# A change to a kernel

A Trainium2 kernel in raw Bass. Each change is traced through the code before it is run; then its result is given, and at the end why.

## The inputs

From the reference program:

~~~python
kernel_name = 'mk_adj_preln_d1_adj_r2_1c3452'
~~~

The reference program's inputs, by name, type and shape:

~~~text
x: float32 [2048, 256]
adj: int32 [2048, 2048]
nodemask: int32 [2048]
L0_gnn_h_target: float32 [2048, 256]
L0_gnn_ln1_scale: float32 [256]
L0_gnn_ln1_bias: float32 [256]
L0_gnn_Wq: float32 [256, 256]
L0_gnn_bq: float32 [256]
L0_gnn_Wk: float32 [256, 256]
L0_gnn_bk: float32 [256]
L0_gnn_Wv: float32 [256, 256]
L0_gnn_bv: float32 [256]
L0_gnn_Wo: float32 [256, 256]
L0_gnn_bo: float32 [256]
L0_gnn_ln2_scale: float32 [256]
L0_gnn_ln2_bias: float32 [256]
L0_gnn_W1: float32 [256, 1024]
L0_gnn_W2: float32 [1024, 256]
~~~

## The kernel

This version passes the check below. Parts that the changes do not touch are left out, as marked.

~~~python
from contextlib import ExitStack
import concourse.bass as bass
from concourse import mybir
F32 = mybir.dt.float32
F32R = mybir.dt.float32r
BF16 = mybir.dt.bfloat16
I32 = mybir.dt.int32
ACT = mybir.ActivationFunctionType
ALU = mybir.AluOpType
AX_X = mybir.AxisListType.X
P = 128
HEADS = 8
HD = 32
EPS = 1e-5
SAFE = 60.0
MASKED = -(2.0 ** 100)
# ... lines 17 to 23 stand in the diff
                    ln2_scale, ln2_bias, W1, W2, out):
    S, D = x.shape
    FF = W1.shape[1]
    NCH = S // CHUNK
    ST = S // P
    DC = D // P
    FC = FF // P
    GROUPS = D // P
    PER = P // HD
    PAIRS = PER // 2
    UG = ST * PAIRS
    UNITS = GROUPS * UG
    AUX = 3 * HD
    KROWS = AUX + 2
    QSCALE = float(HD) ** -0.5
    STACKS = 16 * 3 * PER
# ... lines 40 to 46 stand in the diff
    def add_index(g, i, pair):
        return g * OPS + max(ADDED.index(i) - 1, 0) * PAIRS + pair
    x_rows = x.rearrange("(n p) d -> p n d", p=P)
    ht_rows = h_target.rearrange("(n p) d -> p n d", p=P)
# ... lines 51 to 57 left out
    with ExitStack() as ctx:
        def sb(name, shape, dt, scope=ctx):
            return scope.enter_context(nc.sbuf_tensor(name, shape, dt))
        def sem(name):
# ... lines 62 to 68 stand in the diff
        zeros = ident[0:2, P - ZROW:P]
        ones = sb("ones", [P, HD], F32)
        headsum = sb("headsum", [P, P], BF16)
        gamma1 = sb("gamma1", [P, DC], F32)
# ... lines 73 to 75 left out
        qbias = sb("qbias", [P, GROUPS], F32)
# ... lines 77 to 83 left out
        nmax = sb("nmax", [P, GROUPS], F32)
        bound = sb("bound", [P, 1], F32)
        bound1 = sb("bound1", [1, 1], F32)
# ... lines 87 to 89 left out
        att = ctx.enter_context(ExitStack())
        kst = sb("kst", [P, HEADS, S], F32R, att)
        V = sb("V", [P, ST, D], F32, att)
        early = att.enter_context(ExitStack())
# ... lines 94 to 106 left out
        rows = sb("rows", [P, TILES, D], F32, att)
        with ExitStack() as parts:
            late_hi = sb("late_hi", [P, DC, CHUNK], F32R, parts)
            late_lo = sb("late_lo", [P, DC, CHUNK], F32R, parts)
        proj = sb("proj", [P, GROUPS, CHUNK], F32, att)
# ... lines 112 to 116 left out
        with ExitStack() as early2:
# ... lines 118 to 122 left out
            vsum = sb("vsum", [P, D], F32, early2)
# ... lines 124 to 133 left out
        squares_late = turned_full.bitcast(BF16).rearrange("p d t -> p (d t)")[:, 0:GROUPS * CHUNK].rearrange(
            "p (g t) -> p g t", g=GROUPS)
        squares_early = evac[:].bitcast(BF16).rearrange("p (g t) -> p g t", g=GROUPS)
# ... lines 137 to 190 left out
        vsum_ready = sem("vsum_ready")
# ... lines 192 to 208 left out
        last_k_lo = sem("last_k_lo")
        first_q_lo = sem("first_q_lo")
        k_stacked = [sem("k_stacked_even"), sem("k_stacked_odd")]
        v_projected = sem("v_projected")
        v_ready = sem("v_ready")
        k_norms = sem("k_norms")
# ... lines 215 to 218 left out
        turned = sem("turned")
        affine_out = sem("affine_out")
        hi_ready = sem("hi_ready")
        lo_ready = sem("lo_ready")
        projected = sem("projected")
        proj_out = sem("proj_out")
# ... lines 225 to 229 left out
        norms = sem("norms")
        norm_max = sem("norm_max")
        bound_col = sem("bound_col")
        bound_row = sem("bound_row")
        flag_ready = sem("flag_ready")
# ... lines 235 to 249 left out
        masked = sem("masked")
# ... lines 251 to 287 left out
        gate = {n: sem(f"gate_{n}") for n in ("sp", "pool", "dve", "pe")}
# ... lines 289 to 340 left out
        def stack_keys_lo(queue, c, signal):
            queue.wait_ge(k_split_lo, c + 1)
            for j in range(PER):
                queue.dma_start(kst[HD:2 * HD, j::PER, c * CHUNK:(c + 1) * CHUNK].bitcast(F32),
                                KBUF[c % 2][0][HD * j:HD * j + HD, :, :]).then_inc(signal, 16)
# ... lines 346 to 353 left out
        def _(sp):
# ... lines 355 to 357 left out
            def turn_mask(c, t, par):
                after(adj_in, 16 * (c * TILES + t + 1))
                if isinstance(c, int) and c == 0:
                    dst = mask_flat[:, 0:ST, t * P:(t + 1) * P]
                else:
                    dst = mask_flat[:, bass.ds(par * ST, ST), t * P:(t + 1) * P]
# ... lines 364 to 367 left out
            def stack_queries(c):
                after(split_hi, c + 1)
                base = HEADS if isinstance(c, int) else sp.snap(qpart(c))
                for part in range(3):
# ... lines 372 to 375 left out
                    for j in range(PER):
                        src = proj if part == 2 else proj_hi
# ... lines 378 to 383 left out
            def no_shift(c, base):
                heads = slice(base, base + HEADS) if isinstance(c, int) else bass.ds(base, HEADS)
                dst = qst_flat[AUX:KROWS, heads, :].bitcast(F32).rearrange("r h t -> r (h t)")
# ... lines 387 to 389 left out
            def load_flag():
                return sp.value_load(flag[0:1, 0:1], min_val=0, max_val=1)
            def find_maximum(c, general):
                with sp.If(general):
                    after(stacked, STACKS * (c + 1))
                    after(norms, c + 1)
                    for k in range(HEADS // 2):
                        if k > 1:
                            after(max_masked, (c * HEADS // 2 + k - 1) * TILES * PAIRS * 2)
                        sp.dma_start(qcopy[k % 2][0:AUX],
                                     qst_flat[0:AUX, bass.ds(qpart(c) + 2 * k, 2), :].bitcast(F32)
                                     ).then_inc(q_copied[k % 2], 16)
                    after(max_split, 2 * c + 2)
                    after(q_zeroed, 16 * (c + 1))
                    for t in range(TILES):
                        for part in range(2):
                            sp.dma_start(
                                qst_flat[AUX + part:AUX + part + 1, bass.ds(qpart(c), HEADS),
                                         t * P:(t + 1) * P].bitcast(F32),
                                mrow[t * HEADS:(t + 1) * HEADS, part, :].bitcast(F32)).then_inc(max_stacked, 16)
                with sp.Else():
                    for k in range(2):
                        sp.sem_inc(q_copied[k], 16 * (HEADS // 4))
                    sp.sem_inc(max_stacked, 16 * 2 * TILES)
# ... lines 414 to 454 left out
            sp.sem_inc(k_stacked[(NCH - 1) % 2], 16 * PER)
            sp.wait_ge(first_q_lo, 16 * PER)
            sp.sem_inc(stacked, 16 * PER)
            sp.sem_inc(saved, 32)
            sp.wait_ge(flag_ready, 2)
            general = load_flag()
            sp.sem_inc(flag_read, 1)
            find_maximum(0, general)
            def front(c):
                after(norms, c)
                after(max_turned, c)
                sp.dma_start(rows[:], ht_rows[:, of_chunk(c), :]).then_inc(rows_in, 16)
# ... lines 467 to 475 left out
            with sp.Fori(0, NCH - 1) as c:
# ... lines 477 to 480 left out
                sp.sem_inc(flag_read, 1)
# ... lines 482 to 484 left out
            sp.wait_ge(stacked, STACKS * NCH)
            sp.wait_ge(max_stacked, 16 * 2 * TILES * NCH)
            sp.wait_ge(norms, NCH)
            sp.wait_ge(ht_kept, 16 * NCH)
            sp.wait_ge(mask_turned, 16 * TILES * NCH)
            sp.wait_ge(scored, c * UNITS + 1)
            sp.wait_ge(masked, c * UNITS + SLOTS + 1)
# ... lines 492 to 507 left out
            sp.wait_ge(scored, NCH * UNITS)
            load_mix(0)
            load_targets(0)
            for dst, src in ((gamma1_row, ln1_scale), (beta1_row, ln1_bias), (obias, bo), (gamma2, ln2_scale),
                             (beta2, ln2_bias)):
                sp.dma_start(dst[:], row_vector(src)).then_inc(v3_in, 16)
            with nc.allow_non_contiguous_dma(reason="columns of small vectors"):
                for dst, src in ((gamma2_col, ln2_scale), (beta2_col, ln2_bias)):
                    sp.dma_start(dst[:], column(src)).then_inc(v3_in, 16)
            save_context(c, 1)
            sp.wait_ge(used, NCH * UNITS + RING)
            sp.wait_ge(closed, NCH * GROUPS + 1)
            sp.sem_inc(stage3, 1)
# ... lines 521 to 546 left out
        def _(pool):
            def after(semaphore, value):
                pool.wait_ge(semaphore, value)
                pool.sem_inc(gate["pool"], 1)
            def load_adj(c, t, first=False):
                if not first:
# ... lines 553 to 555 left out
            load_adj(0, 0, first=True)
            pool.dma_start(node_row[:], nodemask.rearrange("(o s) -> o s", o=1).to_broadcast([P, S])
                           ).then_inc(nodes_in, 16)
            nc.gpsimd.memset(ident[:], 0.0).then_inc(pool_made, 1)
            nc.gpsimd.memset(ones[:], 1.0).then_inc(pool_made, 1)
            nc.gpsimd.memset(headsum[:], 0.0).then_inc(pool_made, 1)
            pool.wait_ge(pool_made, 3)
            nc.gpsimd.affine_select(out=ident[:], in_=ident[:], compare_op=ALU.not_equal, fill=1.0, base=0,
                                    pattern=[[-1, P]], channel_multiplier=1).then_inc(pool_made, 1)
            for j in range(PER):
                pool.wait_ge(pool_made, 4 + j)
                nc.gpsimd.memset(headsum[HD * j:HD * j + HD, HD * j:HD * j + HD], 1.0).then_inc(pool_made, 1)
            pool.wait_ge(pool_made, 4 + PER)
            nc.gpsimd.memset(kst[AUX:KROWS].bitcast(F32), 1.0).then_inc(keys_oned, 1)
            pool.wait_ge(keys_oned, 1)
            pool.wait_ge(consts, 1)
            for c in range(NCH):
                wide, (hi, lo) = WIDE[c % 2], RT[c % 2]
                pool.wait_ge(k_affine, DC * (c + 1))
                nc.gpsimd.tensor_tensor(wide, wide, node_row[:, None, c * CHUNK:(c + 1) * CHUNK].to_broadcast(
                    [P, DC, CHUNK]), ALU.mult).then_inc(k_masked, 1)
                pool.wait_ge(k_hi, c + 1)
                if c >= 2:
                    pool.wait_ge(v_projected, c - 1)
# ... lines 580 to 586 stand in the diff
            def queries_lo(c):
                pool.wait_ge(squared, c + 1)
                pool.wait_ge(split_hi, c + 1)
                nc.gpsimd.tensor_tensor(proj[:].bitcast(F32R), proj[:], proj_hi[:], ALU.subtract
                                        ).then_inc(split_lo, 1)
            def find_maximum(c, general):
                with pool.If(general):
                    for k in range(HEADS // 2):
                        for t in range(TILES):
                            if k or t:
                                after(max_masked, ((c * HEADS // 2 + k) * TILES + t) * 2 * 2)
                            pool.dma_start(adj_raw[:], adj_rows[bass.ds(c * TILES + t, 1)].rearrange(
                                "o p s -> (o p) s")).then_inc(max_adj_in, 16)
                    after(max_masked, (c + 1) * TILES * 2 * HEADS)
                with pool.Else():
# ... lines 602 to 607 stand in the diff
                pool.dma_start(qst_flat[2 * HD:3 * HD, HEADS + j:2 * HEADS:PER, :].bitcast(F32),
                               proj[HD * j:HD * j + HD, :, :]).then_inc(first_q_lo, 16)
            pool.wait_ge(flag_ready, 2)
            general = pool.value_load(flag[0:1, 0:1], min_val=0, max_val=1)
            pool.sem_inc(flag_read, 1)
            after(mask_turned, 16 * TILES)
            find_maximum(0, general)
            def add_up(c, g, i, pair):
                def at(tile):
                    return probs[:, ((g * ST + tile) * PAIRS + pair) % RING]
                k = c * ADDS + add_index(g, i, pair)
                pool.wait_ge(exped, c * UNITS + (g * ST + i) * PAIRS + pair + 1)
                if i == ADDED[1]:
                    after(closed, c * GROUPS + g + 1)
                    nc.gpsimd.tensor_tensor(psum2[:, pair], at(ADDED[0]), at(i), ALU.add).then_inc(added, 1)
                else:
                    after(added, k - PAIRS + 1 + 1)
                    nc.gpsimd.tensor_tensor(psum2[:, pair], psum2[:, pair], at(i), ALU.add).then_inc(added, 1)
            def chunk(c, last):
                todo = {
                    (0, 1): lambda: load_adj(c + 1, 0), (0, 6): lambda: load_adj(c + 1, 1),
                    (0, 11): lambda: turned_lo(c + 1, late_hi[:], late_lo[:]), (0, 13): lambda: load_adj(c + 1, 2),
                    (1, 1): lambda: queries_lo(c + 1), (1, 3): lambda: load_adj(c + 1, 3)}
                if last:
                    todo = {(0, 6): lambda: weight_lo(0), (0, 11): lambda: weight_lo(1), (1, 11): lambda: weight_lo(2)}
                for g in range(GROUPS):
                    for i in ADDED[1:]:
                        for pair in range(PAIRS):
                            add_up(c, g, i, pair)
                        if (g, i) in todo:
                            todo[g, i]()
            def weight_lo(k):
                dst, src, hi = ((wo_lo, wo_raw[:], wo_hi), (w1_lo, w1_raw[:], w1_hi), (w2_lo, w2_raw, w2_hi))[k]
                pool.wait_ge(w3_hi, k + 1)
                nc.gpsimd.tensor_tensor(dst[:], src, hi[:].bitcast(F32), ALU.subtract).then_inc(w3_lo, 1)
            pool.sem_inc(added, 1)
            with pool.Fori(0, NCH - 1) as c:
                chunk(c, False)
                after(flag_ready, 2 * (c + 1) + 2)
                general = pool.value_load(flag[0:1, 0:1], min_val=0, max_val=1)
                pool.sem_inc(flag_read, 1)
                after(mask_turned, 16 * TILES * (c + 2))
                find_maximum(c + 1, general)
# ... lines 651 to 653 left out
            def make_residual(c, first=False):
# ... lines 655 to 660 left out
            def finish_y(c, first=False):
# ... lines 662 to 675 left out
                nc.gpsimd.tensor_tensor(xy[:], xr[:], y[:], ALU.add).then_inc(xy_ready, 1)
            nc.gpsimd.tensor_tensor(beta1_row[:], beta1_row[:], obias[:], ALU.add).then_inc(residual, 1)
# ... lines 678 to 684 left out
        def _(act):
            for half in range(2):
                act.wait_ge(norm_a, (half + 1) * (stat_steps(HALF) + 1))
                for t in range(half * HALF, (half + 1) * HALF):
                    nc.scalar.activation(xs[:, t, :], xs[:, t, :], ACT.Relu, bias=shift_s[:, t, :],
                                         scale=rstd_s[:, 0, t, :]).then_inc(rectified, 1)
                if half == 0:
                    act.wait_ge(params_in, 16 * 9)
                    nc.scalar.mul(qbias[:], qbias_in[:], QSCALE).then_inc(w_hi_ready, 1)
                    for i, dst in enumerate((wk_hi, wv_hi, wq_hi)):
                        nc.scalar.copy(dst[:], w_raw[:, i]).then_inc(w_hi_ready, 1)
            def affine(dst, src, signal):
                for d in range(DC):
                    nc.scalar.activation(dst[:, d, :], src[:, d, :], ACT.Identity, bias=beta1[:, d:d + 1],
                                         scale=gamma1[:, d:d + 1]).then_inc(signal, 1)
            def source_out(c):
                whole, hi = KBUF[c % 2]
                act.wait_ge(k_projected, c + 1)
                if c >= 2:
                    act.wait_ge(k_stacked[c % 2], STACKS * (c // 2))
                for g in range(GROUPS):
                    nc.scalar.activation(whole[:, g, :], slot[1][:, g, :], ACT.Identity, bias=kbias[:, g:g + 1]
                                         ).then_inc(k_out, 1)
                act.wait_ge(k_out, GROUPS * (c + 1))
                if c:
                    act.wait_ge(k_norms, c)
                nc.scalar.activation(squares_early, whole[:], ACT.Square).then_inc(k_squared, 1)
                nc.scalar.copy(hi[:].bitcast(F32R), whole[:]).then_inc(k_split_hi, 1)
            for c in range(NCH):
# ... lines 714 to 716 left out
                affine(WIDE[c % 2], slot[0], k_affine)
# ... lines 718 to 723 left out
            def queries_affine(c, src, hi, first=False):
                act.wait_ge(turned, c + 1)
                if first:
                    act.wait_ge(k_lo, NCH - 1)
                    act.wait_ge(v_projected, NCH - 1)
                else:
                    act.wait_ge(ht_kept, 16 * (c + 1))
                    act.wait_ge(stacked, STACKS * c)
                    act.wait_ge(max_stacked, 16 * 2 * TILES * c)
# ... lines 733 to 745 stand in the diff
                nc.scalar.activation(squares_late, proj[:], ACT.Square).then_inc(squared, 1)
# ... lines 747 to 753 stand in the diff
            act.wait_ge(vmean_ready, 1)
            act.sem_inc(evacuated, 2)
            def evacuate(c, g, b):
                G = c * GROUPS + g
# ... lines 758 to 760 left out
            START = AHEAD + 2
            def exponentials(c, u):
                act.wait_ge(masked, c * UNITS + u + 1 + SLOTS)
                r = probs[:, u % RING]
                nc.scalar.activation(r, r, ACT.Exp).then_inc(exped, 1)
            def weight_hi(k):
                dst, src = ((wo_hi, wo_raw[:]), (w1_hi, w1_raw[:]), (w2_hi, w2_raw))[k]
                act.wait_ge(w3_in, 32 if k < 2 else 48)
                nc.scalar.copy(dst[:], src).then_inc(w3_hi, 1)
# ... lines 770 to 776 stand in the diff
                    todo[(g + 1) * UG + AHEAD - 2] = lambda g=g: evacuate(c, g, 0)
                    todo[(g + 1) * UG + AHEAD + 1] = lambda g=g: evacuate(c, g, 1)
                for u in range(START, UNITS + START):
                    if u in todo:
                        todo[u]()
                    if u < UNITS:
                        exponentials(c, u)
                    elif not last:
                        exponentials(n, u - UNITS)
# ... lines 786 to 793 left out
            def turned_y(c):
                act.wait_ge(y_turned, c + 1)
                for d in range(DC):
                    nc.scalar.activation(yT[:, d, :], side[:, d, :], ACT.Identity, bias=beta2_col[:, d:d + 1],
                                         scale=gamma2_col[:, d:d + 1]).then_inc(y_affine, 1)
                act.wait_ge(y_affine, DC * (c + 1))
                nc.scalar.copy(yT_hi[:], yT[:]).then_inc(y_hi, 1)
            def gelu(c, first=False):
                for f in range(FC):
                    act.wait_ge(ff1, c * FC + f + 1)
                    if not (first and f < 2):
                        act.wait_ge(g_split, c * FC + f - 1)
                    h = slot[f % 2][:, f // 2 % 2, :]
# ... lines 807 to 811 left out
            gelu(0, first=True)
# ... lines 813 to 819 left out
        def _(dve):
            nc.vector.memset(kmax[:], 0.0).then_inc(k_norm_max, 1)
            MADE = 1
            def first_norm(half):
# ... lines 824 to 827 left out
                nc.vector.scalar_tensor_tensor(out=shift_s[:, ts], in0=moments_s[:, 0, ts, 0:1], scalar=-1.0,
                                               in1=rstd_s[:, 0, ts], op0=ALU.mult, op1=ALU.mult).then_inc(norm_a, 1)
# ... lines 830 to 836 left out
            def target_norm(src, c):
                dve.wait_ge(rows_in, 16 * (c + 1))
                layer_stats(dve, src, stats, moments, rstd[:], TILES, norm_t, c * LN_STEPS)
# ... lines 840 to 850 left out
            dve.sem_inc(consts, 1)
            dve.wait_ge(w_hi_ready, 4)
            for i, (dst, hi) in enumerate(((wk_lo, wk_hi), (wv_lo, wv_hi), (wq_lo, wq_hi))):
                nc.vector.tensor_tensor(dst[:], w_raw[:, i], hi[:].bitcast(F32), ALU.subtract).then_inc(w_lo_ready, 1)
# ... lines 855 to 857 left out
            def test_mask(c, t):
                dve.wait_ge(mask_turned, 16 * (c * TILES + t + 1))
                if isinstance(c, int) and c == 0:
                    m = mask_flat[:, 0:ST, t * P:(t + 1) * P]
                else:
                    m = mask_flat[:, bass.ds((c % 2) * ST, ST), t * P:(t + 1) * P]
                nc.vector.tensor_scalar(m, m, 0.0, None, ALU.is_equal).then_inc(mask_tested, 1)
            for c in range(NCH):
                dve.wait_ge(v_projected, c + 1)
                nc.vector.tensor_tensor(V[:, c * TILES:(c + 1) * TILES, :], acc4,
                                        vbias[:, None, :].to_broadcast([P, TILES, D]), ALU.add).then_inc(v_ready, 1)
# ... lines 869 to 871 left out
                nc.vector.tensor_tensor(whole[:].bitcast(F32R), whole[:], hi[:], ALU.subtract).then_inc(k_split_lo, 1)
                dve.wait_ge(k_norms, c + 1)
                dve.wait_ge(k_norm_max, MADE + 2 * c)
                nc.vector.tensor_reduce(nmax[:], side[:], AX_X, ALU.max).then_inc(k_norm_max, 1)
# ... lines 876 to 894 stand in the diff
                nc.vector.tensor_scalar(flag[:], bound1[:], SAFE * SAFE, None, ALU.is_gt).then_inc(flag_ready, 1)
            def load_flag(c):
                dve.wait_ge(flag_ready, 2 * c + 2)
                dve.sem_inc(gate["dve"], 1)
                general = dve.value_load(flag[0:1, 0:1], min_val=0, max_val=1)
                dve.sem_inc(flag_read, 1)
                return general
            def find_maximum(c, general):
                with dve.If(general):
                    dve.wait_ge(stacked, STACKS * (c + 1))
                    n = 0
                    for k in range(HEADS // 2):
                        for t in range(TILES):
                            dve.wait_ge(max_adj_in, 16 * ((c * HEADS // 2 + k) * TILES + t + 1))
                            nc.vector.tensor_scalar(adj_raw[:], adj_raw[:], 0.0, None, ALU.is_equal
                                                    ).then_inc(max_tested, 1)
                            dve.wait_ge(max_tested, (c * HEADS // 2 + k) * TILES + t + 1)
                            for h in (2 * k, 2 * k + 1):
                                for half in range(2):
                                    step = c * TILES * HEADS * 2 + n
                                    dve.wait_ge(max_scored, step + 1)
                                    if n:
                                        dve.wait_ge(max_taken, step)
                                    nc.vector.scalar_tensor_tensor(
                                        out=proj[:].rearrange("p a t -> p (a t)"),
                                        in0=adj_raw[:, half * 2 * CHUNK:(half + 1) * 2 * CHUNK], scalar=MASKED,
                                        in1=side[:].rearrange("p a t -> p (a t)"), op0=ALU.mult,
                                        op1=ALU.add).then_inc(max_masked, 1)
                                    dve.wait_ge(max_masked, step + 1)
                                    nc.vector.tensor_reduce(mpart[:, t * HEADS + h, half:half + 1],
                                                            proj[:].rearrange("p a t -> p (a t)"), AX_X, ALU.max
                                                            ).then_inc(max_taken, 1)
                                    n += 1
                    dve.wait_ge(max_taken, (c + 1) * TILES * HEADS * 2)
                    nc.vector.tensor_reduce(mcol[:], mpart[:], AX_X, ALU.max).then_inc(max_col, 1)
                    dve.wait_ge(max_turned, c + 1)
                    nc.vector.tensor_scalar(mneg, side[0:TILES * HEADS, 0, 0:P], -1.0, None, ALU.mult
                                            ).then_inc(max_col, 1)
                    dve.wait_ge(max_col, 2 * c + 2)
                    nc.vector.tensor_copy(mrow[:, 0, :], mneg).then_inc(max_split, 1)
                    dve.wait_ge(max_split, 2 * c + 1)
                    nc.vector.tensor_tensor(mrow[:, 1, :], mneg, mrow[:, 0, :].bitcast(F32), ALU.subtract
                                            ).then_inc(max_split, 1)
                with dve.Else():
                    dve.sem_inc(max_tested, TILES * HEADS // 2)
                    dve.sem_inc(max_masked, TILES * HEADS * 2)
# ... lines 941 to 948 stand in the diff
            def invert(part):
                at = places(part)
                base = INV * part
                dve.wait_ge(sums_in, 16 * (part + 1))
                nc.vector.tensor_scalar(no_edge[:, at], sums[:, at], 0.0, None, ALU.is_equal).then_inc(inverted, 1)
                dve.wait_ge(inverted, base + 1)
                nc.vector.tensor_tensor(sums[:, at], sums[:, at], no_edge[:, at], ALU.add).then_inc(inverted, 1)
                dve.wait_ge(inverted, base + 2)
                nc.vector.reciprocal(sums[:, at], sums[:, at]).then_inc(inverted, 1)
                dve.wait_ge(inverted, base + 3)
                nc.vector.scalar_tensor_tensor(out=sums[:, at], in0=no_edge[:, at], scalar=1.0, in1=sums[:, at],
                                               op0=ALU.is_lt, op1=ALU.mult).then_inc(inverted, 1)
            def ring_free(c, u):
                if u >= RING:
                    return c * UNITS + u - RING + 1
                before = u + (UNITS - 1 - u) // RING * RING
                return c * UNITS + before + 1 - UNITS
            def chunk(c, last):
                n = c + 1
                flagged = []
# ... lines 969 to 976 stand in the diff
                        todo[u]()
                    i = u % UG // PAIRS
                    if u == 0:
                        dve.wait_ge(mask_tested, TILES * (c + 1))
                    dve.wait_ge(scored, c * UNITS + u + 1)
                    dve.wait_ge(used, ring_free(c, u) + RING)
                    k = [add_index(g, j, pr) + 1 for g in range(GROUPS) for j in ADDED for pr in range(PAIRS)
                         if (g * ST + j) * PAIRS + pr <= u - RING]
# ... lines 985 to 991 stand in the diff
            with dve.Fori(0, NCH - 1) as c:
                chunk(c, False)
            chunk(NCH - 1, True)
            def divide(c):
                dve.wait_ge(mix_in, 48 * (c + 1))
                for g in range(GROUPS):
                    nc.vector.tensor_scalar(mean_part[:, g, :], dT[:, g, :], 0.0, vmean[:, g:g + 1],
                                            ALU.is_equal, ALU.mult).then_inc(divided, 1)
                nc.vector.tensor_tensor(cT[:], cT[:], dT[:], ALU.mult).then_inc(divided, 1)
                dve.wait_ge(divided, 4 * c + 3)
                nc.vector.tensor_tensor(cT[:], cT[:], mean_part[:], ALU.add).then_inc(divided, 1)
                dve.wait_ge(c_hi, c + 1)
                nc.vector.tensor_tensor(cT_lo[:], cT[:], cT_hi[:].bitcast(F32), ALU.subtract).then_inc(c_lo, 1)
            def mix(c, first=False):
                dve.wait_ge(attended, c + 1)
                dve.wait_ge(residual, 2 * c + 3)
                if not first:
                    dve.wait_ge(xy_ready, c)
                    dve.wait_ge(y_turned, c)
                nc.vector.tensor_tensor(y[:], side4, ht[:], ALU.add).then_inc(mixed, 1)
# ... lines 1012 to 1022 left out
            def finish(c, first=False):
                dve.wait_ge(ff2, c + 1)
                dve.wait_ge(xy_ready, c + 1)
                if not first:
                    dve.wait_ge(stored, 16 * c)
                for t in range(TILES):
                    node = nodes[:, t:t + 1] if first else nodes[:, bass.ds(c * TILES + t, 1)]
                    nc.vector.scalar_tensor_tensor(out=result[:, t, :], in0=acc4[:, t, :], scalar=node,
                                                   in1=xy[:, t, :], op0=ALU.mult, op1=ALU.add).then_inc(summed, 1)
# ... lines 1032 to 1034 left out
            mix(0, first=True)
# ... lines 1036 to 1040 left out
            finish(0, first=True)
# ... lines 1042 to 1050 left out
        def _(pe):
            def turn(dst, src, t0, signal):
                for t in range(TILES):
                    for d in range(DC):
                        mm = pe.transpose(dst[:, d, t * P:(t + 1) * P], src[:, t0 + t, d * P:(d + 1) * P], ident[:])
                mm.then_inc(signal, 1)
            def project(dst, w_hi, w_lo, hi, lo, signal, groups):
                for g in groups:
                    for d in range(DC):
                        out_cols = slice(g * P, (g + 1) * P)
# ... lines 1061 to 1069 stand in the diff
                pe.wait_ge(norm_b, half * (stat_steps(HALF) + HALF) + stat_steps(HALF)
                           + (c + 1) * TILES - half * HALF)
                if c:
                    pe.wait_ge(k_affine, DC * c)
                turn(slot[0], xs, c * TILES, k_turned)
            def turn_target(c, src, dst):
                pe.wait_ge(norm_t, (c + 1) * LN_STEPS)
                turn(dst, src, 0, turned)
# ... lines 1078 to 1089 stand in the diff
            for c in range(NCH):
                hi, lo = RT[c % 2]
                if c + 1 < NCH:
                    turn_source(c + 1)
                else:
                    pe.wait_ge(k_affine, DC * NCH)
                    turn_target(0, rows_first, slot[0])
# ... lines 1097 to 1099 left out
                project(slot[1], wk_hi, wk_lo, hi, lo, k_projected, range(GROUPS))
                if c:
                    pe.wait_ge(v_ready, c)
                for t in range(TILES):
                    for d in range(DC):
                        ts = slice(t * P, (t + 1) * P)
                        mm = three(pe.matmul, acc4[:, t, :], hi[:, d, ts], lo[:, d, ts],
                                   wv_hi[:, d, :], wv_lo[:, d, :], d == 0, d == DC - 1)
                mm.then_inc(v_projected, 1)
                if c + 1 == NCH:
                    for g in range(GROUPS):
                        project_target(0, *RT[0], slot[0], g)
# ... lines 1112 to 1125 stand in the diff
                pe.wait_ge(flag_ready, 2 * c + 2)
                pe.sem_inc(gate["pe"], 1)
                general = pe.value_load(flag[0:1, 0:1], min_val=0, max_val=1)
                pe.sem_inc(flag_read, 1)
# ... lines 1130 to 1135 stand in the diff
                        for t in range(TILES):
                            for h in range(2):
                                for half in range(2):
                                    if n:
                                        pe.wait_ge(max_masked, c * TILES * HEADS * 2 + n)
                                    for b in range(2):
                                        s0 = (2 * half + b) * CHUNK
                                        mm = pe.matmul(side[:, b, :], qcopy[k % 2][0:AUX, h, t * P:(t + 1) * P],
                                                       kst[0:AUX, 2 * k + h, s0:s0 + CHUNK].bitcast(F32),
                                                       start=True, stop=True)
                                    mm.then_inc(max_scored, 1)
                                    n += 1
                    pe.wait_ge(max_col, 2 * c + 1)
                    pe.transpose(side[0:TILES * HEADS, 0, 0:P], mcol[:], ident[:]).then_inc(max_turned, 1)
                with pe.Else():
                    pe.sem_inc(max_scored, TILES * HEADS * 2)
# ... lines 1152 to 1163 stand in the diff
            def context(c, g, i):
                u = (g * ST + i) * PAIRS
                pe.wait_ge(exped, c * UNITS + u + PAIRS)
                if i == 0:
                    pe.wait_ge(evacuated, 2 * (c * GROUPS + g) + 1)
                for j in range(PER):
                    h = g * PER + j
                    mm = pe.matmul(acc[HD * j:HD * j + HD, 0, :], V[:, i, h * HD:(h + 1) * HD],
                                   probs[:, (u + j // 2) % RING, j % 2, :], start=(i == 0), stop=(i == ST - 1))
                if i == ST - 1:
                    mm.then_inc(context_done, 1)
                elif i in ADDED:
                    mm.then_inc(used, PAIRS)
            def add_sums(c, g, i):
                u = (g * ST + i) * PAIRS
                first = i == TAKEN[0]
                if first:
                    pe.wait_ge(evacuated, 2 * (c * GROUPS + g) + 2)
                for j in range(PER):
                    mm = pe.matmul(acc[HD * j:HD * j + HD, 1, :], ones[:], probs[:, (u + j // 2) % RING, j % 2, :],
                                   start=first, stop=False)
                mm.then_inc(used, PAIRS)
            def close(c, g):
                pe.wait_ge(added, c * ADDS + (g + 1) * OPS + 1)
                for j in range(PER):
                    mm = pe.matmul(acc[HD * j:HD * j + HD, 1, :], ones[:], psum2[:, j // 2, j % 2, :],
                                   start=False, stop=True)
                mm.then_inc(closed, 1)
            def queries_ready(c):
                pe.wait_ge(stacked, STACKS * (c + 1))
                pe.wait_ge(q_zeroed, 16 * (c + 1))
# ... lines 1195 to 1209 stand in the diff
                        scores(n, u + AHEAD - UNITS)
                    k = u // PAIRS
                    if u % PAIRS == 0:
                        context(c, k // ST, k % ST)
                    elif k % ST not in ADDED:
# ... lines 1215 to 1219 left out
            for k in range(2):
                pe.wait_ge(k_stacked[k], STACKS * NCH // 2)
            queries_ready(0)
            for u in range(AHEAD):
                scores(0, u)
# ... lines 1225 to 1228 left out
            def attend(c):
                pe.wait_ge(c_lo, c + 1)
                for t in range(TILES):
                    ts = slice(t * P, (t + 1) * P)
                    for d in range(DC):
                        mm = three(pe.matmul, side4[:, t, :], cT_hi[:, d, ts], cT_lo[:, d, ts],
                                   wo_hi[:, d, :], wo_lo[:, d, :], d == 0, d == DC - 1)
                mm.then_inc(attended, 1)
            def turn_y(c):
                pe.wait_ge(norm_y, (c + 1) * LN_STEPS)
                turn(side, y, 0, y_turned)
            def widen(c, first=False):
                pe.wait_ge(y_lo, c + 1)
                for f in range(FC):
                    if not (first and f < 4):
                        pe.wait_ge(gelu_out, 2 * (c * FC + f - 3))
                    fs = slice(f * P, (f + 1) * P)
                    for d in range(DC):
                        mm = three(pe.matmul, slot[f % 2][:, f // 2 % 2, :], w1_hi[:, d, fs], w1_lo[:, d, fs],
                                   yT_hi[:, d, :], yT_lo[:, d, :], d == 0, d == DC - 1)
                    mm.then_inc(ff1, 1)
            def narrow(c, first=False, last=False):
                pe.wait_ge(g_split, FC * (c + 1))
                if not first:
                    pe.wait_ge(summed, TILES * c)
                for t in range(TILES):
                    if t == TILES - 1 and not last:
                        turn_y(c + 1)
                    ts = slice(t * P, (t + 1) * P)
                    for f in range(FC):
                        mm = three(pe.matmul, acc4[:, t, :], g_hi[:, f, ts], g_lo[:, f, ts],
                                   w2_hi[:, f, :], w2_lo[:, f, :], f == 0, f == FC - 1)
                mm.then_inc(ff2, 1)
# ... lines 1262 to 1275 left out
def kernel(**inputs):
# ... lines 1277 to 1282 left out
    for name in _INS:
        a = _np.ascontiguousarray(inputs[name])
        arrays[f"in_{name}"] = a
        args.append(nc.dram_tensor(f"in_{name}", a.shape, _mybir.dt.from_np(a.dtype), kind="ExternalInput").ap())
    shape = inputs['x'].shape
    args.append(nc.dram_tensor("out_0", shape, _mybir.dt.float32, kind="ExternalOutput").ap())
# ... lines 1289 to 1291 left out
~~~

## The check

Each version is built for the chip and then run in the instruction-level simulator with its race detector on. The run must end, and the outputs must be finite and agree with the reference within bounds. A version can fail by a data race, a semaphore race, a deadlock, NaN or inf, wrong values, a read of memory that it has not written, or a refusal by the build. The simulator fills memory that was never written with NaN and refuses most reads of bytes that still belong to an earlier tile.

## Change 1, to the kernel above

~~~diff
--- before.py
+++ after.py
@@ -17,7 +17,7 @@
 CHUNK = 512
 TILES = CHUNK // P
 RING = 8
-SLOTS = 2
+SLOTS = 3
 RSQRT_GUESS = 0x5F3759DF
 NEWTON = 3
 def graph_attention(nc, x, adj, nodemask, h_target, ln1_scale, ln1_bias, Wq, bq, Wk, bk, Wv, bv, Wo, bo,
@@ -40,7 +40,21 @@
     HALF = ST // 2
     ZROW = 64
     ADDED = [0, 1, 3, 6, 8, 11, 13]
-    AHEAD = SLOTS + 4
+    AHEAD = 6
+    BORROWED = {20: "turned", 31: "projected 0", 33: "projected 1", 43: "norms", 49: "bound"}
+    assert (UNITS + len(BORROWED)) % SLOTS == 0
+    def slot_order(last):
+        order = []
+        for u in range(UNITS):
+            if u in BORROWED and not last:
+                order.append(BORROWED[u])
+            order.append(u)
+        return order
+    def place(what, last=False):
+        return slot_order(last).index(what) % SLOTS
+    def place_before(what, last=False):
+        at = slot_order(last).index(what) - SLOTS
+        return at if at < 0 else slot_order(last)[at]
     TAKEN = [i for i in range(ST) if i not in ADDED]
     OPS = (len(ADDED) - 1) * PAIRS
     ADDS = GROUPS * OPS
@@ -62,7 +76,7 @@
             return ctx.enter_context(nc.semaphore(name))
         slot = [ctx.enter_context(nc.psum_tensor(f"slot{i}", [P, 2, CHUNK], F32)) for i in range(SLOTS)]
         acc = ctx.enter_context(nc.psum_tensor("acc", [P, 2, CHUNK], F32))
-        side = ctx.enter_context(nc.psum_tensor("side", [P, 2, CHUNK], F32))
+        side = slot[SLOTS - 1]
         side4 = side[:].rearrange("p a (b c) -> p (a b) c", c=D)
         acc4 = acc[:].rearrange("p a (b c) -> p (a b) c", c=D)
         ident = sb("ident", [P, P], F32)
@@ -580,7 +594,6 @@
                 nc.gpsimd.tensor_tensor(lo[:], wide, hi[:].bitcast(F32), ALU.subtract).then_inc(k_lo, 1)
                 if c + 1 < TILES:
                     load_adj(0, c + 1)
-            stack_keys_lo(pool, NCH - 1, last_k_lo)
             def turned_lo(c, hi, lo):
                 pool.wait_ge(hi_ready, c + 1)
                 nc.gpsimd.tensor_tensor(lo, turned_full, hi.bitcast(F32), ALU.subtract).then_inc(lo_ready, 1)
@@ -602,6 +615,7 @@
                     pool.sem_inc(max_adj_in, 16 * TILES * HEADS // 2)
             pool.wait_ge(v_projected, NCH - 1)
             turned_lo(0, RT[0][0][:], RT[0][1][:])
+            stack_keys_lo(pool, NCH - 1, last_k_lo)
             queries_lo(0)
             pool.wait_ge(split_lo, 1)
             for j in range(PER):
@@ -733,13 +747,10 @@
                 affine(turned_full, src, affine_out)
                 act.wait_ge(affine_out, DC * (c + 1))
                 nc.scalar.copy(hi, turned_full).then_inc(hi_ready, 1)
-            def queries_out(c, src, first=False):
-                act.wait_ge(projected, GROUPS * (c + 1))
-                if first:
-                    act.wait_ge(k_stacked[0], STACKS * NCH // 2)
-                for g in range(GROUPS):
-                    nc.scalar.activation(proj[:, g, :], src[:, g, :], ACT.Identity, bias=qbias[:, g:g + 1],
-                                         scale=QSCALE).then_inc(proj_out, 1)
+            def queries_out(c, src, g):
+                act.wait_ge(projected, GROUPS * c + g + 1)
+                nc.scalar.activation(proj[:, g, :], src[:, g, :], ACT.Identity, bias=qbias[:, g:g + 1],
+                                     scale=QSCALE).then_inc(proj_out, 1)
             def queries_split(c):
                 act.wait_ge(proj_out, GROUPS * (c + 1))
                 act.wait_ge(lo_ready, c + 1)
@@ -747,7 +758,9 @@
                 nc.scalar.copy(proj_hi[:].bitcast(F32R), proj[:]).then_inc(split_hi, 1)
             queries_affine(0, slot[0], RT[0][0][:], first=True)
             source_out(NCH - 1)
-            queries_out(0, slot[0], first=True)
+            act.wait_ge(k_stacked[0], STACKS * NCH // 2)
+            for g in range(GROUPS):
+                queries_out(0, slot[0], g)
             queries_split(0)
             act.wait_ge(vmean_done, 1)
             nc.scalar.mul(vmean[:], acc[:, 0, 0:GROUPS], 1.0 / S).then_inc(vmean_ready, 1)
@@ -770,7 +783,10 @@
             def chunk(c, last):
                 n = c + 1
                 todo = {
-                    17: lambda: queries_affine(n, side, late_hi[:]), 33: lambda: queries_out(n, side), 34: lambda: queries_split(n)}
+                    21: lambda: queries_affine(n, slot[place("turned")], late_hi[:]),
+                    32: lambda: queries_out(n, slot[place("projected 0")], 0),
+                    34: lambda: queries_out(n, slot[place("projected 1")], 1),
+                    35: lambda: queries_split(n)}
                 if last:
                     todo = {10: lambda: weight_hi(0), 16: lambda: weight_hi(1), 50: lambda: weight_hi(2)}
                 for g in range(GROUPS):
@@ -876,19 +892,17 @@
                 dve.wait_ge(k_norm_max, MADE + 2 * c + 1)
                 nc.vector.tensor_tensor(kmax[:], kmax[:], nmax[:], ALU.max).then_inc(k_norm_max, 1)
                 test_mask(0, c)
-            dve.wait_ge(v_ready, NCH)
-            nc.vector.tensor_reduce(vsum[:], V[:].rearrange("p i d -> p d i"), AX_X, ALU.add).then_inc(vsum_ready, 1)
             dve.wait_ge(k_norm_max, MADE + 2 * NCH)
-            def target_bound(c):
+            def target_bound(c, src):
                 dve.wait_ge(norms, c + 1)
-                nc.vector.tensor_reduce(nmax[:], side[:], AX_X, ALU.max).then_inc(norm_max, 1)
+                nc.vector.tensor_reduce(nmax[:], src[:], AX_X, ALU.max).then_inc(norm_max, 1)
                 dve.wait_ge(norm_max, 2 * c + 1)
                 nc.vector.tensor_tensor(nmax[:], nmax[:], kmax[:], ALU.mult).then_inc(norm_max, 1)
                 dve.wait_ge(norm_max, 2 * c + 2)
                 nc.vector.tensor_reduce(bound[:], nmax[:], AX_X, ALU.max).then_inc(bound_col, 1)
-            def decide(c, first=False):
+            def decide(c, src, first=False):
                 dve.wait_ge(bound_row, c + 1)
-                nc.vector.tensor_reduce(bound1[:], side[0:1, 0, 0:P], AX_X, ALU.max).then_inc(flag_ready, 1)
+                nc.vector.tensor_reduce(bound1[:], src[0:1, 0, 0:P], AX_X, ALU.max).then_inc(flag_ready, 1)
                 dve.wait_ge(flag_ready, 2 * c + 1)
                 if not first:
                     dve.wait_ge(flag_read, 4 * c)
@@ -941,8 +955,10 @@
                     dve.sem_inc(max_taken, TILES * HEADS * 2)
                     dve.sem_inc(max_col, 2)
                     dve.sem_inc(max_split, 2)
-            target_bound(0)
-            decide(0, first=True)
+            target_bound(0, side)
+            decide(0, side, first=True)
+            dve.wait_ge(v_ready, NCH)
+            nc.vector.tensor_reduce(vsum[:], V[:].rearrange("p i d -> p d i"), AX_X, ALU.add).then_inc(vsum_ready, 1)
             dve.sem_inc(masked, SLOTS)
             general = load_flag(0)
             find_maximum(0, general)
@@ -969,8 +985,8 @@
                 todo = {20: lambda: invert(0)} if last else {
                     10: lambda: target_norm(rows, n),
                     12: lambda: layer_apply(rows, moments, rstd, TILES, norm_t),
-                    16: lambda: test_mask(n, 0), 24: lambda: test_mask(n, 1), 47: lambda: target_bound(n),
-                    40: lambda: test_mask(n, 2), 51: lambda: decide(n), 57: lambda: test_mask(n, 3),
+                    16: lambda: test_mask(n, 0), 24: lambda: test_mask(n, 1), 45: lambda: target_bound(n, slot[place("norms")]),
+                    40: lambda: test_mask(n, 2), 51: lambda: decide(n, slot[place("bound")]), 57: lambda: test_mask(n, 3),
                     60: lambda: flagged.append(load_flag(n))}
                 for u in range(UNITS):
                     if u in todo:
@@ -985,7 +1001,7 @@
                     dve.wait_ge(added, c * ADDS + (k[-1] if k else 0) + 1)
                     m = mask_flat[:, bass.ds((c % 2) * ST + i, 1), :].to_broadcast([P, 2, CHUNK])
                     nc.vector.scalar_tensor_tensor(out=probs[:, u % RING], in0=m, scalar=MASKED,
-                                                   in1=slot[u % SLOTS][:], op0=ALU.mult, op1=ALU.add
+                                                   in1=slot[place(u, last)][:], op0=ALU.mult, op1=ALU.add
                                                    ).then_inc(masked, 1)
                 if not last:
                     find_maximum(n, flagged[0])
@@ -1061,9 +1077,9 @@
                         mm = three(pe.matmul, dst[:, g, :], w_hi[:, d, out_cols], w_lo[:, d, out_cols],
                                    hi[:, d, :], lo[:, d, :], d == 0, d == DC - 1)
                 mm.then_inc(signal, 1)
-            def take_norms(squares, signal):
+            def take_norms(squares, dst, signal):
                 for g in range(GROUPS):
-                    mm = pe.matmul(side[:, g, :], headsum[:], squares[:, g, :], start=True, stop=True)
+                    mm = pe.matmul(dst[:, g, :], headsum[:], squares[:, g, :], start=True, stop=True)
                 mm.then_inc(signal, 1)
             def turn_source(c):
                 half = c * TILES // HALF
@@ -1078,12 +1094,12 @@
             def project_target(c, hi, lo, dst, g):
                 pe.wait_ge(lo_ready, c + 1)
                 project(dst, wq_hi, wq_lo, hi, lo, projected, [g])
-            def target_norms(c):
+            def target_norms(c, dst):
                 pe.wait_ge(squared, c + 1)
-                take_norms(squares_late, norms)
-            def bound_to_row(c):
+                take_norms(squares_late, dst, norms)
+            def bound_to_row(c, dst):
                 pe.wait_ge(bound_col, c + 1)
-                pe.transpose(side[0:1, 0, 0:P], bound[:], ident[:]).then_inc(bound_row, 1)
+                pe.transpose(dst[0:1, 0, 0:P], bound[:], ident[:]).then_inc(bound_row, 1)
             pe.wait_ge(pool_made, 4 + PER)
             turn_source(0)
             pe.wait_ge(w_lo_ready, 3)
@@ -1112,14 +1128,14 @@
                 pe.wait_ge(k_squared, c + 1)
                 if c:
                     pe.wait_ge(k_norm_max, 3 + 2 * c - 1)
-                take_norms(squares_early, k_norms)
+                take_norms(squares_early, side, k_norms)
             pe.wait_ge(k_norm_max, 3 + 2 * NCH - 1)
-            target_norms(0)
+            target_norms(0, side)
+            bound_to_row(0, side)
             pe.wait_ge(vsum_ready, 1)
             for g in range(GROUPS):
                 mm = pe.matmul(acc[:, 0, g:g + 1], vsum[:, g * P:(g + 1) * P], ones[:, 0:1], start=True, stop=True)
             mm.then_inc(vmean_done, 1)
-            bound_to_row(0)
             pe.sem_inc(used, RING)
             pe.sem_inc(closed, 1)
             def load_flag(c):
@@ -1130,6 +1146,8 @@
                 return general
             def find_maximum(c, general):
                 with pe.If(general):
+                    pe.wait_ge(masked, c * UNITS + SLOTS)
+                    pe.sem_inc(gate["pe"], 1)
                     n = 0
                     for k in range(HEADS // 2):
                         pe.wait_ge(q_copied[k % 2], 16 * (HEADS // 4 * c + k // 2 + 1))
@@ -1152,12 +1170,24 @@
                     pe.sem_inc(max_turned, 1)
             general = load_flag(0)
             find_maximum(0, general)
-            def scores(c, u):
+            def slot_free(c, what, last=False):
+                before = place_before(what, last)
+                if not isinstance(before, str):
+                    pe.wait_ge(masked, c * UNITS + before + 1 + SLOTS)
+                elif before == "turned":
+                    pe.wait_ge(affine_out, DC * (c + 2))
+                elif before == "norms":
+                    pe.wait_ge(norm_max, 2 * (c + 1) + 1)
+                elif before == "bound":
+                    pe.wait_ge(flag_ready, 2 * (c + 1) + 1)
+                else:
+                    pe.wait_ge(proj_out, GROUPS * (c + 1) + int(before[-1]) + 1)
+            def scores(c, u, last=False):
                 g, i, pair = u // UG, u % UG // PAIRS, u % PAIRS
-                pe.wait_ge(masked, c * UNITS + u + 1)
+                slot_free(c, u, last)
                 for k in range(2):
                     h = g * PER + 2 * pair + k
-                    mm = pe.matmul(slot[u % SLOTS][:, k, :], kst[0:KROWS, h, i * P:(i + 1) * P],
+                    mm = pe.matmul(slot[place(u, last)][:, k, :], kst[0:KROWS, h, i * P:(i + 1) * P],
                                    qst_flat[0:KROWS, bass.ds(qpart(c) + h, 1), :].rearrange("p o t -> p (o t)"),
                                    start=True, stop=True)
                 mm.then_inc(scored, 1)
@@ -1195,15 +1225,21 @@
                 pe.wait_ge(max_stacked, 16 * 2 * TILES * (c + 1))
             def chunk(c, last):
                 n = c + 1
-                todo = {} if last else {
-                    14: lambda: turn_target(n, rows, side), 25: lambda: project_target(n, late_hi, late_lo, side, 0),
-                    27: lambda: project_target(n, late_hi, late_lo, side, 1), 37: lambda: target_norms(n),
-                    41: lambda: bound_to_row(n), UNITS - AHEAD: lambda: find_maximum(n, load_flag(n))}
+                steps = {
+                    "turned": lambda dst: turn_target(n, rows, dst),
+                    "projected 0": lambda dst: project_target(n, late_hi, late_lo, dst, 0),
+                    "projected 1": lambda dst: project_target(n, late_hi, late_lo, dst, 1),
+                    "norms": lambda dst: target_norms(n, dst),
+                    "bound": lambda dst: bound_to_row(n, dst)}
                 for u in range(UNITS):
-                    if u in todo:
-                        todo[u]()
+                    if not last and u + AHEAD in BORROWED:
+                        step = BORROWED[u + AHEAD]
+                        slot_free(c, step)
+                        steps[step](slot[place(step)])
+                    if not last and u == UNITS - AHEAD:
+                        find_maximum(n, load_flag(n))
                     if u + AHEAD < UNITS:
-                        scores(c, u + AHEAD)
+                        scores(c, u + AHEAD, last)
                     elif not last:
                         if u == UNITS - AHEAD:
                             queries_ready(n)
~~~

### Trace

1. Hunks in order.
   - SLOTS goes from 2 to 3.
   - AHEAD becomes the literal 6. BORROWED, `slot_order`, `place` and `place_before` are added.
   - `side` becomes `slot[SLOTS - 1]`.
   - Pool: `stack_keys_lo(pool, ...)` moves behind `turned_lo(0)`.
   - ACT: `queries_out` takes one group. Chunk places become 21, 32, 34, 35.
   - DVE: vsum moves behind `decide(0)`. `target_bound` and `decide` take a source. Chunk place 47 becomes 45. Masking reads `slot[place(u, last)]`.
   - PE: `take_norms`, `target_norms` and `bound_to_row` take a destination. `bound_to_row(0)` moves ahead of vmean. The general branch gains a masked wait. `slot_free` replaces the old wait in `scores`. `chunk` issues borrowed steps.

2. Sizes. HEADS·HD = 256 gives D = 256, GROUPS = 2, DC = 2, PER = 4, PAIRS = 2. The two halves of 2·CHUNK give S = 2048, ST = 16, NCH = 4, UG = 32, UNITS = 64. The assert sees (64 + 5) % 3 = 0. AHEAD was 2 + 4 = 6 already. PSUM: three slots of two 2 KiB banks plus acc is 8 banks, as before (two slots, acc, side). It fits.

3. Slot order of a non-last chunk. Units 0..19 stand at 0..19, turned at 20, units 20..30 at 21..31, projected 0 at 32, units 31 and 32 at 33 and 34, projected 1 at 35, units 33..42 at 36..45, norms at 46, units 43..48 at 47..52, bound at 53, units 49..63 at 54..68. The borrowed slots are 2, 2, 2, 1, 2. Since 69 % 3 = 0, the next chunk starts at slot 0. In the last chunk `place` is u % 3. The first six units are fetched by `scores(n, ...)` with last=False, where both orders give u % 3, so DVE with last=True reads the same slot.

4. Does `slot_free` name the right previous reader at the seam? Masked starts at 3, so finished unit k means c·64 + k + 4. Unit 0 has at = -3 and waits c·64 + 1, which is finished unit 61 of the previous chunk. Position 66 there is unit 61. For c = 0 the value 1 is met by `dve.sem_inc(masked, SLOTS)`. The seam closes.

5. Middle trips.
   - Turned follows unit 17, and unit 22 follows turned: `affine_out, DC * (c + 2)`. The first call gives 2 and chunk c adds 2, so the wait is both reads done.
   - Projected 0 follows unit 28. Projected 1 follows projected 0: proj_out 2(c+1)+1, the first group's read. Unit 35 waits 2(c+1)+2.
   - Norms follows unit 40. Unit 45 waits norm_max 2(c+1)+1, the reduce itself.
   - Bound follows unit 46. Unit 51 waits flag_ready 2(c+1)+1, again the reading reduce.
   
   Each is incremented by the reading instruction, on one engine, so no foreign increment can satisfy it.

6. Deadlock at turned? PE at u=14 waits masked unit 17, then norm_t, which DVE issues at 10 and 12. PE u=16 holds scores(22) for ACT place 21. ACT needs exp(20), masked 20 and scored 20, issued at PE u=14. Ring room needs used 12, given by `context` at PE u=12, and the add of unit 12 on Pool, which needs earlier exponentials and, ahead of it in Pool's queue, waits that earlier work meets. It moves.

7. Deadlock at the projections? PE u=25 waits masked 28 (scored at u=22) and lo_ready. Pool gives it after exped 23, since `turned_lo` stands at (0, 11), and hi_ready came from ACT 21. PE u=27 waits for ACT 32, hence exp(31). Unit 31 is scored at u=25, and its ring needs used 23 (context at u=22). PE u=29 waits for ACT 34, hence exp(33), scored at u=27, used 25 from `add_sums` at u=25. ACT's evacuation at 36 comes behind both, so the group close cannot be in that loop.

8. Norms and bound. ACT 35 gives squared. PE u=37 waits masked 40. PE u=39 holds scores(45) for DVE 45, which needs masked 44, scored at u=38 and used 36 from `add_sums` at u=37. PE u=43 waits masked 46 and bound_col, both reachable. PE u=45 holds scores(51) for DVE 51, behind masked 50, scored at u=44. `decide(n)` waits flag_read 4n, reads finished before this chunk's work. No cycle appears.

9. `find_maximum` overwrites `side`, now slot 2. Could unit 63 or another unit still be read there? In the general branch `pe.wait_ge(masked, c * UNITS + SLOTS)` means all units below c·64 are masked. At PE u=58 units through 63 are already issued, and their ring needs used 55 (context at u=54), so the wait ends. The bound read is behind flag_ready 2n+2 in `load_flag`. Afterwards unit 2 of chunk n waits only masked n·64+3, which does not cover the `mneg` read of `side`. `queries_ready(n)` waits max_stacked, whose DMAs follow max_split, which follows mneg. It is ordered by that.

10. ACT's split queries. The first call reads `slot[0][:, 0]` while PE writes `slot[0][:, 1]`. The Trainium skill's PSUM page makes a collision a matter of the same bank and quadrant. Each [P, 512] fp32 half is its own bank, so these differ. `project` increments once per call with `[g]`, so `GROUPS * c + g + 1` counts correctly. `queries_split` still waits both.

11. Pool move. `turned_lo(0)` needs v_projected 3 and hi_ready 1, which ACT gives before `source_out(3)`. The keys copy then waits k_split_lo 4 from DVE, which needs v_projected 4 and k_split_hi, none of them behind last_k_lo. PE's `project_target(0)` gets lo_ready sooner. Previously lo_ready followed only the issue of that DMA, never its landing; issue is not completion, so no buffer protection by the DMA's completion is lost. What lo_ready did imply is k_split_lo 4; `proj` is still guarded by k_stacked[0], while the placement of `proj_hi` is in lines left out.

12. DVE and PE starts. PE order is target_norms, bound_to_row, vsum wait; DVE order is target_bound, decide, vsum. They match. vmean writes acc after vsum_ready, behind v_ready, so acc's V reads are done. The flag is now set before vsum is written: SP and Pool may enter the general branch earlier. Whether qcopy shares vsum's early2 bytes stands in lines left out, so it gives no finding.

13. Stage 3 writes `side` and slots 0 and 1. The last contexts wait exped for every unit, and exp follows masked, so all slot reads are done before `attend`.

14. Weighing. No fault is established by the printed lines. The riskiest new access is the next unit's scores written over a borrowed slot, closed by `slot_free`, and over `side` after the maximum, closed by `queries_ready`. The residual doubt is memory overlap of vsum and proj_hi in hidden allocations. The forecast is that the version passes.

Verdict before the run: it passes the check (chance of passing: 75 in 100).

### Result

The version read memory that it had not written, or went out of bounds.

~~~text
RuntimeError: Attempt to read data for sbuf tensor late_hi (id: 42) accessed memory that's potentially conflicting with
  - proj (line 74, 
~~~

## Trying a fix

The message, cut after `proj (line 74,`, names a read of `late_hi` (id: 42) in bytes shared with `proj`. The `parts` stack closes before `proj` is allocated, and both take 2·512·4 = 4096 bytes per partition. The old `queries_out` waited `projected, GROUPS * (c + 1)`. The changed line waits `GROUPS * c + g + 1`, so ACT place 32 writes `proj[:, 0, :]` after group 0, while group 1 at PE u=27 must still read `late_hi` for every `d`. `slot_free` even forces that order: "projected 1" waits for group 0's `proj_out`. The repair needs both projections before either copy. Restoring the wait alone would deadlock, so the `proj_out` wait before "projected 1" goes too. Positions 32 and 35 share slot 2 but write different halves, both free since masked unit 28.

~~~diff
--- before.py
+++ after.py
@@ -749,5 +749,5 @@
                 nc.scalar.copy(hi, turned_full).then_inc(hi_ready, 1)
             def queries_out(c, src, g):
-                act.wait_ge(projected, GROUPS * c + g + 1)
+                act.wait_ge(projected, GROUPS * (c + 1))
                 nc.scalar.activation(proj[:, g, :], src[:, g, :], ACT.Identity, bias=qbias[:, g:g + 1],
                                      scale=QSCALE).then_inc(proj_out, 1)
@@ -1181,6 +1181,6 @@
                 elif before == "bound":
                     pe.wait_ge(flag_ready, 2 * (c + 1) + 1)
-                else:
-                    pe.wait_ge(proj_out, GROUPS * (c + 1) + int(before[-1]) + 1)
+                elif before == "projected 1":
+                    pe.wait_ge(proj_out, GROUPS * (c + 2))
             def scores(c, u, last=False):
                 g, i, pair = u // UG, u % UG // PAIRS, u % PAIRS
~~~

ACT 32 now waits for PE u=27, which needs units up to 32 issued, masked 30, exponentials up to 27 and lo_ready, which Pool gives after exped 23 and hi_ready from ACT 21, so no cycle forms. Unit 35 still waits for both `proj_out` increments. All reads of `late_hi` and `late_lo` precede the writes to `proj`. The remaining risk is a second overlap the first fault hid, such as `vsum` with a buffer of the general branch, since the flag no longer implies that vmean was computed. Chance of passing: 77 in 100.

The patched version passed the check.

The run confirms that no conflicting read of `late_hi` remains; the patched version was not run on a chip. The patch cures the fault. In the chunks it gives up copying group 0 before group 1 is projected, the order that `slot_free` forced; both groups now hold slot 2 together. The first call of `queries_out` waits for both projections again too. The two edits were only tested jointly, so the run does not prove that the restored wait alone would deadlock. Nor does it settle the forecast's doubt about `vsum`, which rests on left-out allocations.

## Why change 1 failed

The rule comes from the code: ACT may write `proj` only after PE's last read of `late_hi`. Before the change, ACT waited for both projections ahead of its first write, and that wait put PE's reads of `late_hi` ahead of the writes to `proj`. The first trip, c = 0, meets the bad order; the prologue's query reads `RT[0]` instead.

A chip would be harmed too: by the code, the second projection would take query outputs in its high input part and give wrong scores, with no wait to prevent it (not run).

The trace in hindsight. Step 10 went wrong. It cleared the split queries on PSUM banks and on the `projected` count, and asked only what `queries_out` reads. It never asked which SBUF bytes `proj` occupies or who still reads them, though the allocations are printed.

Step 5 had already set down the decisive order, "Projected 1 follows projected 0", with the wait 2(c+1)+1, but treated `proj_out` as proof of a finished read only, not also of a write. Step 7 likewise took the alternation of PE and ACT for mere absence of deadlock.

Step 14 was false in saying that the printed lines establish no fault. It placed the remaining doubt in hidden allocations of vsum and `proj_hi`, while the deciding pair was visible, and named the wrong accesses as riskiest. The slot numbers of step 3 and the ring counts of step 7 recount correctly. Step 3 gives both projections slot 2; the patched version can drop the wait between them because they write different halves of it.

To carry over. When a wait for a whole result is split into per-part waits, check the destination's bytes as well as the source's: a buffer allocated after a closed scope may lie on an operand that the later parts still read.
